# A change to a kernel

A Trainium2 kernel in raw Bass. Each change is traced through the code before it is run; then its result is given, and at the end why.

## The inputs

From the reference program:

~~~python
kernel_name = 'mk_flamingo_gated_d2_seqx_r4_f47b0b'
~~~

The reference program's inputs, by name, type and shape:

~~~text
x: float32 [8, 256, 256]
ctx_1024: float32 [8, 77, 256]
g_xattn: float32 [2]
g_ffn: float32 [2]
L0_xattn_Wq: float32 [256, 256]
L0_xattn_Wk: float32 [256, 256]
L0_xattn_Wv: float32 [256, 256]
L0_xattn_Wo: float32 [256, 256]
L0_ffn_wg: float32 [256, 8]
L0_ffn_w1: float32 [8, 256, 1024]
L0_ffn_b1: float32 [8, 1024]
L0_ffn_w2: float32 [8, 1024, 256]
L0_ffn_b2: float32 [8, 256]
L1_xattn_Wq: float32 [256, 256]
L1_xattn_bq: float32 [256]
L1_xattn_Wk: float32 [256, 256]
L1_xattn_bk: float32 [256]
L1_xattn_Wv: float32 [256, 256]
L1_xattn_bv: float32 [256]
L1_xattn_Wo: float32 [256, 256]
L1_xattn_bo: float32 [256]
L1_ffn_clip_x: float32 [1]
L1_ffn_clip_down: float32 [1]
L1_ffn_w_gate: float32 [704, 256]
L1_ffn_w_up: float32 [704, 256]
L1_ffn_w_down: float32 [256, 704]
~~~

## The kernel

This version passes the check below. Parts that the changes do not touch are left out, as marked.

~~~python
from contextlib import ExitStack
import numpy as np
import concourse.bass as bass
from concourse import mybir
F32 = mybir.dt.float32
BF16 = mybir.dt.bfloat16
U32 = mybir.dt.uint32
ALU = mybir.AluOpType
ACT = mybir.ActivationFunctionType
AX_X = mybir.AxisListType.X
ABSMAX = bass.bass_isa.ReduceOp.absmax
P = 128
B, TQ, D = 8, 256, 256
TC = 77
H, DH = 16, 16
DK = D // P
NT = B * TQ // P
E, F = 8, 1024
FK = F // P
CAP = B * TQ // E
SLOTS = E * CAP
I = 704
IK = (I + P - 1) // P
# ... lines 24 to 27 left out
QMAX = 127.0
# ... lines 29 to 35 stand in the diff
        self.parity = off % 2
        self.static = isinstance(i, int)
        self.n = 2 * i + off if self.static else i * 2 + off
    def shift(self, k):
        return Round(self.i, self.off + k, self.count)
    @property
    def valid(self):
        return not self.static or 0 <= self.n < self.count
    @property
    def half(self):
        return self.i + self.off // 2
class Stage:
    def __init__(self, sem, per):
        self.sem, self.per = sem, per
    def at(self, r, step=None):
        return r.n * self.per + (self.per if step is None else step)
def rounds(eng, body, count, first, last, lo, hi):
    for n in range(first, 2 * lo):
        body(Round(0, n, count))
    with eng.Fori(lo, hi) as i:
        body(Round(i, 0, count))
        body(Round(i, 1, count))
    for n in range(2 * hi, last + 1):
        body(Round(0, n, count))
def build(nc, a, out):
    with ExitStack() as ctx:
        def sb(name, shape, dt=F32):
            return ctx.enter_context(nc.sbuf_tensor(name, shape, dt))
        def sem(name):
            return ctx.enter_context(nc.semaphore(name))
        def stage(name, per):
            return Stage(sem(name), per)
        def carve(base, shapes):
            at, out = 0, []
            for shape in shapes:
                size = int(np.prod(shape))
                axes = "abcd"[:len(shape)]
                v = base[:, at:at + size]
                if len(shape) > 1:
                    v = v.rearrange(f"p ({' '.join(axes)}) -> p {' '.join(axes)}", **dict(zip(axes, shape)))
                out.append(v)
                at += size
# ... lines 78 to 87 stand in the diff
            (NT, D),
# ... lines 89 to 99 left out
        w0, = carve(w0b, [(4, DK, D)])
# ... lines 101 to 105 left out
        ctxT = sb("ctxT", [P, DK, B * TC])
        ctxb = sb("ctxb", [P, 2, DK, TC])
        wg = sb("wg", [P, DK, E])
        ident = sb("ident", [P, P])
# ... lines 110 to 113 left out
        headmask = sb("headmask", [P, P // DH])
        iota8 = sb("iota8", [P, E])
        iotaT = sb("iotaT", [P, TQ])
        mhalf = sb("mhalf", [P, 2])
        epsc = sb("epsc", [P, 2])
# ... lines 119 to 121 left out
        gates4 = sb("gates4", [P, 4])
# ... lines 123 to 133 left out
        st = sb("st", [P, 2, 6])
        mv = sb("mv", [P, 2, 2])
        vare = sb("vare", [P, 2])
        nmean = sb("nmean", [P, 2])
        nmr = sb("nmr", [P, 2])
        rstd = sb("rstd", [P, 2])
        st2 = sb("st2", [P, 2, 6])
        mv2 = sb("mv2", [P, 2, 2])
        vare2 = sb("vare2", [P, 2])
        nmean2 = sb("nmean2", [P, 2])
        nmr2 = sb("nmr2", [P, 2])
# ... lines 145 to 151 stand in the diff
        topi = sb("topi", [P, 2, 8], U32)
        eidx = sb("eidx", [P, 2, 2])
        ntop = sb("ntop", [P, 2])
        mask = sb("mask", [P, 2, 2, E], BF16)
# ... lines 156 to 168 stand in the diff
        b2 = sb("b2", [P, 2, D])
        dsp = sb("dsp", [P, 2, CAP // P, D])
        dspT = sb("dspT", [P, 2, DK, CAP])
# ... lines 172 to 196 left out
        wqs = (wq0[:], as_wq(ctxT[:].rearrange("p k s -> p (k s)")), as_wq(xn2[:].rearrange("p u t d -> p (u t d)")))
# ... lines 198 to 203 stand in the diff
            "x0", "x1", "w0", "w1a", "ctxT", "small", "b1", "bias", "dft", "idft", "corrm", "wdft", "wnat0", "wnat1", "wnat2")}
# ... lines 205 to 209 left out
        scat = [[sem(f"scattered_{u}{t}") for t in range(2)] for u in range(2)]
        stored = [sem(f"expert_rows_stored_{u}") for u in range(2)]
        gath = [sem(f"gathered_{t % 2}{t // 2}") for t in range(NT)]
        outs = sem("out_stored")
        passed = sem("waits_passed")
# ... lines 215 to 231 stand in the diff
        x2s, ln3, rs3, ap3, x2b = stage("x2", 2), stage("ln3_statistics", 4), stage("ln3_rstd", 4), stage("ln3", 2), stage("x2_bias", 1)
        pXH, eXH, pQF, pr = stage("xn_spectrum", 1), stage("xn_spectrum_copied", 1), stage("q_spectrum", 1), stage("spectra_products", 4)
        pCO, tk, tx, pWT, eWT, pWF, eWF = (stage("correlation", 1), stage("delays", 16), stage("delays_exp", 1), stage("delays_transposed", 1),
# ... lines 235 to 237 left out
        ln4, rs4, ap4, mx4 = stage("ln4_statistics", 4), stage("ln4_rstd", 4), stage("ln4", 2), stage("ln4_max", 1)
# ... lines 239 to 253 left out
        def alone(eng):
            eng.sem_inc(passed, 1)
        def load_gu(eng, m):
            eng.dma_start(wnat[:, 0:IK - 1, :], a["wgu"][m, 0:P * (IK - 1), :].rearrange("(m p) d -> p m d", p=P)).then_inc(ld[f"wnat{m}"], 16)
            eng.dma_start(wnat[0:TAIL, IK - 1, :], a["wgu"][m, P * (IK - 1):I, :]).then_inc(ld[f"wnat{m}"], 16)
        @block.sync
        def _(sp):
            xv = a["x"].rearrange("(t p) d -> p t d", p=P)
            sp.dma_start(x[:, 0:4, :], xv[:, 0:4, :]).then_inc(ld["x0"], 16)
            sp.dma_start(ctxT[:], a["ctxT"]).then_inc(ld["ctxT"], 16)
            sp.dma_start(w0[:], a["w0"]).then_inc(ld["w0"], 16)
            sp.dma_start(x[:, 4:NT, :], xv[:, 4:NT, :]).then_inc(ld["x1"], 16)
# ... lines 266 to 271 stand in the diff
                sp.dma_start(b2[:, e], a["b2"][e].partition_broadcast(P)).then_inc(ldb2[e], 16)
            sp.wait_ge(wtail, 1)
            load_gu(sp, 0)
            sp.dma_start(w1a[:], a["w1a"]).then_inc(ld["w1a"], 16)
            sp.dma_start(dft[:], a["dft"]).then_inc(ld["dft"], 16)
# ... lines 277 to 309 left out
        def _(gp):
            c = 0
            def const(ins):
                nonlocal c
                c += 1
                ins.then_inc(consts.sem, 1)
# ... lines 316 to 320 left out
            const(gp.memset(zeroc[:], 0.0))
            const(gp.memset(magicc[:], MAGIC))
# ... lines 323 to 335 stand in the diff
            gp.wait_ge(consts.sem, c)
            const(gp.affine_select(out=headmask[:], in_=headmask[:], compare_op=ALU.is_ge, fill=0.0, base=DH - 1, pattern=[[DH, P // DH]], channel_multiplier=-1))
# ... lines 338 to 348 stand in the diff
                gp.tensor_tensor(v[:], m[:, :, 1], epsc[:], ALU.add).then_inc(rs.sem, 1)
                gp.wait_ge(rs.sem, rs.at(r, 2))
                if r.shift(-1).valid:
                    gp.wait_ge(ap.sem, ap.at(r.shift(-1)))
                gp.tensor_tensor(o[:], v[:], mhalf[:], ALU.pow).then_inc(rs.sem, 1)
                gp.wait_ge(rs.sem, rs.at(r, 3))
# ... lines 355 to 368 stand in the diff
                for t in range(2):
# ... lines 370 to 398 stand in the diff
            gp.wait_ge(wp, 5)
# ... lines 400 to 405 stand in the diff
                for t in range(lo, hi):
                    gp.indirect_dma_start(out=yg[:, t, :], out_offset=None, in_=yexp,
                                          in_offset=bass.IndirectOffsetOnAxis(ap=slotg[:, t:t + 1], axis=0)).then_inc(gath[t], 16)
# ... lines 409 to 450 left out
        def _(pe):
            ring = (ps[:, 4], ps[:, 5])
            def mm(o, l, r, k, n):
                return pe.matmul(o, l, r, start=(k == 0), stop=(k == n - 1))
            def k0():
                pe.wait_ge(ld["ctxT"], 16)
                pe.wait_ge(ld["w0"], 16)
                for c in range(DK):
                    for n in range(2):
                        cols = slice(n * B * TC // 2, (n + 1) * B * TC // 2)
# ... lines 461 to 487 stand in the diff
                pe.wait_ge(kb.sem, kb.at(r))
# ... lines 489 to 491 left out
                for h0, h1 in ((0, 6), (6, 8), (8, 12), (12, 16)):
                    c, n = h0 // 8, h0 // SH
                    ins = pe.matmul(ps[:, n, (h0 - n * SH) * TC:(h1 - n * SH) * TC], qT[:, r.parity, c, t * P:(t + 1) * P],
                                    kbd[:, r.parity, c, h0 - 8 * c:h1 - 8 * c, :].rearrange("p h k -> p (h k)"), start=True, stop=True)
                ins.then_inc(pS.sem, 1)
# ... lines 497 to 520 stand in the diff
                turn(2)
# ... lines 522 to 537 stand in the diff
                    ins = pe.transpose(ps[:, 7, k * P:(k + 1) * P], ao[:, t, k * P:(k + 1) * P], ident[:])
                ins.then_inc(pOT.sem, 1)
            def project(r, t):
                pe.wait_ge(eOT.sem, eOT.at(r, t + 1))
                if t and r.shift(-1).valid:
                    pe.wait_ge(sl.sem, sl.at(r.shift(-1), 1))
                if not t and r.shift(-1).valid:
                    pe.wait_ge(gx.sem, gx.at(r.shift(-1)))
                if t and not r.shift(-1).valid:
                    pe.wait_ge(x1s.sem, x1s.at(r, 1))
                for k in range(DK):
# ... lines 549 to 555 stand in the diff
                    elif r.shift(1).valid:
                        pe.wait_ge(eOT.sem, eOT.at(r.shift(1), 1))
                    for k in range(DK):
                        ins = pe.transpose(ps[:, 7, k * P:(k + 1) * P], xn2[:, r.parity, t, k * P:(k + 1) * P], ident[:])
                    ins.then_inc(pX2.sem, 1)
# ... lines 561 to 565 left out
            def positions(r):
# ... lines 567 to 577 left out
            def body(r):
# ... lines 579 to 597 left out
                if p.valid:
# ... lines 599 to 605 stand in the diff
            pe.wait_ge(ld["dft"], 16)
            def kv_time(r):
                pe.wait_ge(cb2.sem, cb2.at(r))
# ... lines 609 to 667 left out
            def turn_gu(m, first):
                pe.wait_ge(wp, 5 * (m + 1))
                for k in range(DK):
                    dst = ps[:, 4 + k, 0:IK * P // 2].bitcast(BF16)
# ... lines 672 to 682 left out
            for g in range(2):
                pe.wait_ge(ewp, 3 + g)
                dst = ps[:, 4 + g, 0:3 * D // 2].bitcast(BF16).rearrange("p (m d) -> p m d", m=3)
# ... lines 686 to 762 left out
            def turn_x(r):
# ... lines 764 to 766 left out
                dst = ps[:, r.parity, 0:TQ].bitcast(BF16).rearrange("p (k s) -> p k s", k=DK)
# ... lines 768 to 801 left out
        def _(act):
            act.wait_ge(ld["small"], 48)
            act.activation(gates4[:], gates4[:], ACT.Tanh).then_inc(tan.sem, 1)
            act.activation(clips[:], clips[:], ACT.Exp, scale=-1.0).then_inc(tan.sem, 1)
            for n in range(4):
                act.wait_ge(pk0.sem, n + 1)
# ... lines 808 to 814 stand in the diff
                if r.shift(-1).valid:
                    act.wait_ge(pWO.sem, pWO.at(r.shift(-1), t + 1))
                act.copy(aoT[:, t].rearrange("p k s -> p (k s)"), ps[:, 7, 0:2 * P]).then_inc(eOT.sem, 1)
# ... lines 818 to 839 stand in the diff
                for t in range(2):
                    act.wait_ge(pX2.sem, pX2.at(r, t + 1))
# ... lines 842 to 852 stand in the diff
                    copy_out(p, 1)
                if b.valid:
                    copy_probs(b, 0)
# ... lines 856 to 861 stand in the diff
                    copy_router(p)
                if b.valid:
                    copy_probs(b, 1)
                if p.valid:
# ... lines 866 to 872 stand in the diff
                for m in range(2):
                    act.copy(KVF[:, r.n, m, :], ps[:, 2 + m, :]).then_inc(eKF.sem, 1)
            rounds(act, copy_kf, B, 0, B - 1, 1, B // 2)
            def gelu(r):
                if r.shift(-2).valid:
                    act.wait_ge(pG2.sem, pG2.at(r.shift(-2)))
                for f in range(FK):
                    act.wait_ge(pG1.sem, pG1.at(r, f // 2 + 1))
                    act.activation(hid[:, r.parity, f], ps[:, 2 + f // 2, (f % 2) * CAP:(f % 2 + 1) * CAP], ACT.Gelu_apprx_tanh,
                                   bias=b1[:, bass.ds(r.n * FK + f, 1)]).then_inc(gl.sem, 1)
# ... lines 883 to 896 left out
            for g in range(2):
                act.wait_ge(pwp, 5 + g)
                src = ps[:, 4 + g, 0:3 * D // 2].bitcast(BF16)
                if g == 0:
                    act.copy(wdT[:, 0:3].rearrange("p m d -> p (m d)"), src).then_inc(ewp, 1)
                else:
                    act.copy(wdT[:, 3:5].rearrange("p m d -> p (m d)"), src[:, 0:2 * D]).then_inc(ewp, 1)
                    act.copy(wdT[0:TAIL, 5], src[0:TAIL, 2 * D:3 * D]).then_inc(ewp, 1)
            act.wait_ge(pwp, 7)
            act.copy(dscale[:], ps[:, 2, 0:D]).then_inc(ewp, 1)
            def copy_xh(r):
                act.wait_ge(pXH.sem, pXH.at(r))
# ... lines 909 to 918 stand in the diff
                        act.wait_ge(pXH.sem, pXH.at(r.shift(-2)))
                    normalise_with(r, rs3, ap3, rstd, nmr, lambda t: xn[:, r.parity, t])
# ... lines 921 to 967 left out
            def quant_h(r):
# ... lines 969 to 974 left out
                if q.valid:
# ... lines 976 to 978 left out
                    act.activation(hq[:, q.parity, 0:HA], hr[:, q.parity, 0:HA], ACT.Identity, bias=nmagic[:]).then_inc(hqa.sem, 1)
# ... lines 980 to 1005 stand in the diff
                s = ps[:, 0:whole, 0:SH * TC].rearrange("p n (h k) -> p n h k", h=SH)
                s4 = ps[:, whole, 0:n * TC].rearrange("p (h k) -> p h k", h=n)
                dv.tensor_reduce(mx[:, t, 0:whole * SH].rearrange("p (n h) -> p n h", h=SH), s, AX_X, ALU.max)
# ... lines 1009 to 1019 stand in the diff
                v = ps[:, 6, 0:H * (DH + 1)].rearrange("p (h d) -> p h d", h=H)
                dv.reciprocal(rden[:, t], v[:, :, DH]).then_inc(nv.sem, 1)
# ... lines 1022 to 1024 left out
                dv.tensor_tensor(ao[:, t].rearrange("p (h d) -> p h d", h=H), v[:, :, 0:DH],
                                 rden[:, t][:, :, None].broadcast_to([P, H, DH]), ALU.mult).then_inc(nv.sem, 1)
            def residual1(r, t):
                dv.wait_ge(pWO.sem, pWO.at(r, t + 1))
# ... lines 1029 to 1040 stand in the diff
                lg = ps[:, 3, 0:2 * E].rearrange("p (t e) -> p t e", t=2)
                for t in range(2):
                    dv.max(top[:, t], lg[:, t]).then_inc(ga.sem, 1)
                dv.wait_ge(ga.sem, ga.at(r, 2))
# ... lines 1045 to 1062 left out
            def place(r):
                n = 0
                def step(ins):
                    nonlocal n
                    n += 1
                    ins.then_inc(sl.sem, 1)
                    dv.wait_ge(sl.sem, sl.at(r, n))
                dv.wait_ge(pLOC.sem, pLOC.at(r))
                dv.wait_ge(gx.sem, gx.at(r))
# ... lines 1072 to 1089 stand in the diff
                if b.valid:
# ... lines 1091 to 1106 left out
            dv.memset(wnat[TAIL:P, IK - 1, :], 1.0).then_inc(wtail, 1)
# ... lines 1108 to 1118 stand in the diff
            dv.wait_ge(ld["bias"], 64)
            def bias_kv(r):
                dv.wait_ge(pKV.sem, pKV.at(r))
# ... lines 1122 to 1125 left out
            def quantise(m, v, o):
                nr = v.shape[1]
# ... lines 1128 to 1144 left out
            def expert(r):
# ... lines 1146 to 1153 left out
                if q.valid:
                    dv.wait_ge(pG2.sem, pG2.at(q))
                    dv.wait_ge(ldb2[q.parity], 16 * (q.half + 1))
                    if q.shift(-2).valid:
                        dv.wait_ge(stored[q.parity], 16 * q.half)
# ... lines 1159 to 1180 stand in the diff
                    dv.wait_ge(pr.sem, pr.at(r.shift(-1)))
                q = ps[:, 6 + r.parity, :].rearrange("p (m d) -> p m d", m=2)
                dv.tensor_tensor(prod[:, 0:2], q, KVF[:, r.n, :, 0:D], ALU.mult).then_inc(pr.sem, 1)
                dv.tensor_tensor(prod[:, 2], q[:, 1], KVF[:, r.n, 0, 0:D], ALU.mult).then_inc(pr.sem, 1)
# ... lines 1185 to 1205 left out
            def step(ins):
                nonlocal n
                n += 1
                ins.then_inc(tk.sem, 1)
                dv.wait_ge(tk.sem, n)
# ... lines 1211 to 1240 left out
            def residual3(r):
                dv.wait_ge(pY.sem, pY.at(r))
                dv.wait_ge(x2b.sem, x2b.at(r))
                xv = x[:, bass.ds(r.n * 2, 2), :]
# ... lines 1245 to 1253 stand in the diff
                                 apply_absolute_value=True).then_inc(mx4.sem, 1)
# ... lines 1255 to 1398 left out
~~~

## The check

Each version is built for the chip and then run in the instruction-level simulator with its race detector on. The run must end, and the outputs must be finite and agree with the reference within bounds. A version can fail by a data race, a semaphore race, a deadlock, NaN or inf, wrong values, a read of memory that it has not written, or a refusal by the build. The simulator fills memory that was never written with NaN and refuses most reads of bytes that still belong to an earlier tile.

## Change 1, to the kernel above

~~~diff
--- before.py
+++ after.py
@@ -29,7 +29,12 @@
 MAGIC = 1.5 * 2.0 ** 23
 HA = 2
 SH = 6
-HG = 4
+TCP = 80
+HB, KB = 8, 16
+KC = TCP // KB
+NC = (H // HB) * KC
+GROUPS = ((0, 4), (4, 8), (8, NC))
+NG = len(GROUPS)
 class Round:
     def __init__(self, i, off, count):
         self.i, self.off, self.count = i, off, count
@@ -78,10 +83,12 @@
             assert at <= base.shape[1], (at, base.shape)
             return out
         pool = sb("pool", [P, 9 * 2048])
-        (kbd, prob, probT, k0T, xnT, qT, ao, aoT, x2T, zeros) = carve(pool, [
+        (kbd, prob, probT, k0T, xnT, qT, ao, aoT, x2T, zeros, vblk, vpk) = carve(pool, [
             (2, DK, P // DH, TC),
-            (2, H, TC), (2, H, P), (DK, B * TC), (DK, TQ), (2, DK, TQ), (2, D), (2, DK, P), (2, DK, P), (1024,)])
-        probT = probT[0:TC]
+            (2, H, TCP), (2, NC, P), (DK, B * TC), (DK, TQ), (2, DK, TQ), (2, D), (2, DK, P), (2, DK, P), (1024,),
+            (2, NC, HB, DH + 1),
+            (KC, B, 2, DH)])
+        v0s, = carve(vblk[0:TC].rearrange("p u c h d -> p (u c h d)"), [(HB, B, 2, DH)])
         (hid, yex, KVF, yg, wdTw) = carve(pool, [
             (2, FK, CAP), (2, CAP // P, D),
             (B, 2, 2 * D),
@@ -145,7 +152,6 @@
         rstd2 = sb("rstd2", [P, 2])
         xn = sb("xn", [P, 2, 2, D])
         xn2 = sb("xn2", [P, 2, 2, D])
-        v0 = sb("v0", [TC, 2, H, DH + 1])
         mx = sb("mx", [P, 2, H])
         rden = sb("rden", [P, 2, H])
         top = sb("top", [P, 2, 8])
@@ -156,13 +162,13 @@
         seen = sb("seen", [P, 2, E], BF16)
         seen1 = sb("seen1", [P, E])
         gexp = sb("gexp", [P, 2, E])
-        gsum = sb("gsum", [P, 2])
+        gsum = sb("gsum", [P, NT])
         lm = sb("lm", [P, 2, E])
         pos = sb("pos", [P, 2])
-        slot = sb("slot", [P, 2])
-        keep = sb("keep", [P, 2])
+        slot = sb("slot", [P, NT])
+        keep = sb("keep", [P, NT])
         skip = sb("skip", [P, 2])
-        grec = sb("grec", [P, 2])
+        grec = sb("grec", [P, NT])
         slots = sb("slots", [P, 2, 2], U32)
         slotg = sb("slotg", [P, NT], U32)
         gk = sb("gk", [P, NT])
@@ -198,6 +204,7 @@
         wqd = wqs[2].rearrange("p m d -> p (m d)")[:, 0:2 * I].rearrange("p (h i) -> p h i", h=2)
         wnd = wnat[:].rearrange("p m d -> p (m d)")[:, 0:2 * I].rearrange("p (h i) -> p h i", h=2)
         ps = ctx.enter_context(nc.psum_tensor("ps", [P, 8, 512], F32))
+        vdram = nc.dram_tensor("values_by_head", [HB, TCP, B * 2 * DH], F32, kind="Internal").ap()
         disp = nc.dram_tensor("dispatched", [SLOTS, D], F32, kind="Internal").ap()
         yexp = nc.dram_tensor("expert_rows", [SLOTS, D], F32, kind="Internal").ap()
         ld = {n: sem("loaded_" + n) for n in (
@@ -215,17 +222,20 @@
         wtail = sem("weights_tail_set")
         consts = stage("consts_ready", 1)
         tan = stage("gates_tanh", 1)
-        ln1, rs1 = stage("ln1", 6), stage("ln1_rstd", 2)
-        cb, kb = stage("ctx_batch_copied", 1), stage("keys_block_diagonal", 1)
+        ln1, rs1, ap1 = stage("ln1_statistics", 4), stage("ln1_rstd", 4), stage("ln1", 2)
+        kb, vb = stage("keys_block_diagonal", 1), stage("values_block_diagonal", 1)
+        pV, eV = sem("values_product"), sem("values_copied")
+        vpad, vst, vld, vones = sem("values_padded"), sem("values_stored"), sem("values_loaded"), sem("value_ones")
         pk0, ek0 = stage("k0T_product", 1), stage("k0T_copied", 1)
-        pA, eA = stage("xT_v_q_product", 3), stage("xT_v_q_copied", 3)
+        pA, eA = stage("xT_q_product", 2), stage("xT_q_copied", 2)
         pS, ms, ex = stage("scores", 2), stage("scores_less_max", 4), stage("probabilities", 2)
-        pPT, ePT, pAV = stage("prob_transposed", 8), stage("probT_copied", 8), stage("attended", 2)
+        pPT, ePT, pAV = stage("prob_transposed", 2 * NG), stage("probT_copied", 2 * NG), stage("attended", 2)
         nv = stage("attended_normalised", 4)
         pOT, eOT, pWO, x1s = stage("ao_transposed", 2), stage("aoT_copied", 2), stage("ao_projected", 2), stage("x1", 2)
-        ln2, rs2 = stage("ln2", 6), stage("ln2_rstd", 2)
+        ln2, rs2, ap2 = stage("ln2_statistics", 4), stage("ln2_rstd", 4), stage("ln2", 2)
         pX2, eX2, pLG = stage("x2_transposed", 2), stage("x2T_copied", 2), stage("router_logits", 1)
-        ga, gx, pLOC, sl = stage("chosen", 9), stage("gate_exp", 2), stage("positions", 1), stage("slots_known", 11)
+        ga, gx, pLOC, sl = stage("chosen", 9), stage("gate_exp", 2), stage("positions", 1), stage("slots_known", 6)
+        bulk = sem("gates_and_slots")
         pD, eD = stage("dsp_transposed", 1), stage("dspT_copied", 1)
         pG1, gl, pG2, ye = stage("hidden_product", 4), stage("hidden_gelu", 8), stage("expert_product", 1), stage("expert_rows", 1)
         cb2, pKV, eKV, pKF, eKF = stage("ctx_batch2", 1), stage("kv_product", 1), stage("kv_biased", 1), stage("kv_spectrum", 1), stage("kv_spectrum_copied", 2)
@@ -266,6 +276,11 @@
             for dst, src in ((wg[:], a["wg"]), (gates4[:], a["gates"].partition_broadcast(P)), (clips[:], a["clips"].partition_broadcast(P))):
                 sp.dma_start(dst, src).then_inc(ld["small"], 16)
             sp.dma_start(b1[:], a["b1"]).then_inc(ld["b1"], 16)
+            sp.wait_ge(eV, B)
+            sp.dma_start(vdram[:, 0:TC, :].rearrange("h k n -> k h n"), v0s.rearrange("k h b g d -> k h (b g d)")).then_inc(vst, 16)
+            sp.wait_ge(vpad, 16)
+            sp.wait_ge(vst, 16)
+            sp.dma_start(vpk.rearrange("p c b g d -> p c (b g d)"), vdram.rearrange("h (k c) n -> (h k) c n", c=KC)).then_inc(vld, 16)
             for e in range(2):
                 sp.dma_start(w1[:, e], a["w1"][e]).then_inc(ldw1[e], 16)
                 sp.dma_start(w2[:, e], a["w2"][e]).then_inc(ldw2[e], 16)
@@ -323,13 +338,14 @@
             const(gp.memset(nmagic[:], -MAGIC))
             const(gp.memset(onesf[:], 1.0))
             const(gp.memset(onesb[:], 1.0))
-            const(gp.memset(v0[:], 1.0))
+            const(gp.memset(prob, 0.0))
             const(gp.memset(seen[:], 0.0))
             const(gp.iota(iota8[:], [[1, E]], base=0, channel_multiplier=0, allow_small_or_imprecise_dtypes=True))
             const(gp.iota(iotaT[:], [[1, TQ]], base=0, channel_multiplier=0, allow_small_or_imprecise_dtypes=True))
             gp.wait_ge(consts.sem, c)
             for e in range(SLOTS * D // (P * 1024)):
                 gp.dma_start(disp.rearrange("(e p t) d -> e p (t d)", p=P, t=4)[e], zeros[:]).then_inc(zeroed, 16)
+            gp.dma_start(vdram[:, TC:TCP, :], zeros[0:HB, 0:(TCP - TC) * B * 2 * DH].rearrange("h (k n) -> h k n", k=TCP - TC)).then_inc(vpad, 16)
             const(gp.affine_select(out=ident[:], in_=ident[:], compare_op=ALU.not_equal, fill=1.0, base=0, pattern=[[-1, P]], channel_multiplier=1))
             const(gp.affine_select(out=trib[:], in_=onesb[:], compare_op=ALU.is_ge, fill=0.0, base=0, pattern=[[1, P]], channel_multiplier=-1))
             const(gp.affine_select(out=headmask[:], in_=headmask[:], compare_op=ALU.is_ge, fill=0.0, base=0, pattern=[[-DH, P // DH]], channel_multiplier=1))
@@ -338,11 +354,6 @@
             const(gp.tensor_copy(identb[:], ident[:]))
             assert c == CONSTS
             gp.wait_ge(consts.sem, c)
-            def rstd_of(r, ln, rs, step, m, v, o):
-                gp.wait_ge(ln.sem, ln.at(r, step))
-                gp.tensor_tensor(v[:], m[:, :, 1], epsc[:], ALU.add).then_inc(rs.sem, 1)
-                gp.wait_ge(rs.sem, rs.at(r, 1))
-                gp.tensor_tensor(o[:], v[:], mhalf[:], ALU.pow).then_inc(rs.sem, 1)
             def scales_of(r, ln, rs, ap, m, v, o, nm, nr):
                 gp.wait_ge(ln.sem, ln.at(r, 4))
                 gp.tensor_tensor(nm[:], zeroc[:], m[:, :, 0], ALU.subtract).then_inc(rs.sem, 1)
@@ -355,14 +366,19 @@
                 gp.tensor_tensor(nr[:], nm[:], o[:], ALU.mult).then_inc(rs.sem, 1)
             def keys(r):
                 if r.shift(-2).valid:
-                    gp.wait_ge(pA.sem, pA.at(r.shift(-2), 2))
-                gp.tensor_copy(ctxb[:, r.parity], ctxT[:, :, bass.ds(r.n * TC, TC)]).then_inc(cb.sem, 1)
-                if r.shift(-2).valid:
                     gp.wait_ge(pS.sem, pS.at(r.shift(-2)))
                 for k in range(DK):
                     ins = gp.tensor_tensor(kbd[:, r.parity, k], k0T[:, k, None, bass.ds(r.n * TC, TC)].broadcast_to([P, P // DH, TC]),
                                            headmask[:, :, None].broadcast_to([P, P // DH, TC]), ALU.mult)
                 ins.then_inc(kb.sem, 1)
+            def values(r):
+                if r.shift(-2).valid:
+                    gp.wait_ge(pAV.sem, pAV.at(r.shift(-2)))
+                for g in range(2):
+                    ins = gp.tensor_tensor(vblk[:, r.parity, g * KC:(g + 1) * KC, :, 0:DH],
+                                           vpk[:, :, r.n, g, None, :].broadcast_to([P, KC, HB, DH]),
+                                           headmask[:, None, :, None].broadcast_to([P, KC, HB, DH]), ALU.mult)
+                ins.then_inc(vb.sem, 1)
             def scatter(r):
                 gp.wait_ge(sl.sem, sl.at(r))
                 alone(gp)
@@ -370,29 +386,37 @@
                     gp.indirect_dma_start(out=disp, out_offset=bass.IndirectOffsetOnAxis(ap=slots[:, r.parity, t:t + 1], axis=0),
                                           in_=xn2[:, r.parity, t, :], in_offset=None, bounds_check=SLOTS - 1,
                                           oob_is_err=False).then_inc(scat[r.parity][t], 16)
-            gp.wait_ge(ld["ctxT"], 16)
+            scales_of(Round(0, 0, B), ln1, rs1, ap1, mv, vare, rstd, nmean, nmr)
             gp.wait_ge(ek0.sem, 4)
-            rstd_of(Round(0, 0, B), ln1, rs1, 4, mv, vare, rstd)
             keys(Round(0, 0, B))
-            rstd_of(Round(0, 1, B), ln1, rs1, 4, mv, vare, rstd)
+            scales_of(Round(0, 1, B), ln1, rs1, ap1, mv, vare, rstd, nmean, nmr)
+            gp.wait_ge(vld, 16)
+            for u in range(2):
+                ins = gp.tensor_copy(vblk[:, u, :, :, DH], headmask[:, None, :].broadcast_to([P, NC, HB]))
+            ins.then_inc(vones, 1)
+            gp.wait_ge(vones, 1)
+            values(Round(0, 0, B))
+            def ctx2(r):
+                if r.shift(-2).valid:
+                    gp.wait_ge(pKV.sem, pKV.at(r.shift(-2)))
+                gp.tensor_copy(ctxb[:, r.parity], ctxT[:, :, bass.ds(r.n * TC, TC)]).then_inc(cb2.sem, 1)
+            ctx2(Round(0, 0, B))
+            ctx2(Round(0, 1, B))
             gp.wait_ge(zeroed, 16 * (SLOTS * D // (P * 1024)))
             def body(r):
                 if r.shift(1).valid:
                     keys(r.shift(1))
-                if r.shift(-1).valid:
-                    rstd_of(r.shift(-1), ln2, rs2, 4, mv2, vare2, rstd2)
+                    values(r.shift(1))
+                if r.shift(-1).valid:
+                    scales_of(r.shift(-1), ln2, rs2, ap2, mv2, vare2, rstd2, nmean2, nmr2)
                 if r.shift(2).valid:
-                    rstd_of(r.shift(2), ln1, rs1, 4, mv, vare, rstd)
+                    scales_of(r.shift(2), ln1, rs1, ap1, mv, vare, rstd, nmean, nmr)
                 if r.shift(-1).valid:
                     scatter(r.shift(-1))
             rounds(gp, body, B, 0, B, 1, 3)
-            def ctx2(r):
-                if r.shift(-2).valid:
-                    gp.wait_ge(pKV.sem, pKV.at(r.shift(-2)))
-                else:
-                    gp.wait_ge(pA.sem, pA.at(Round(0, B - 1, B), 2))
-                gp.tensor_copy(ctxb[:, r.parity], ctxT[:, :, bass.ds(r.n * TC, TC)]).then_inc(cb2.sem, 1)
-            rounds(gp, ctx2, B, 0, B - 1, 1, B // 2)
+            with gp.Fori(1, B // 2) as i:
+                ctx2(Round(i, 0, B))
+                ctx2(Round(i, 1, B))
             gp.wait_ge(tan.sem, 2)
             gp.wait_ge(ld["bias"], 64)
             gp.tensor_scalar(bo[:], bo[:], gates4[:, 1:2], None, ALU.mult).then_inc(bosc, 1)
@@ -400,6 +424,7 @@
             load_gu(gp, 1)
             gp.wait_ge(wp, 10)
             gp.dma_start(wnd, a["wd"].rearrange("(h p) i -> p h i", p=P)).then_inc(ld["wnat2"], 16)
+            gp.wait_ge(bulk, 5)
             for u in range(2):
                 gp.wait_ge(stored[u], 16 * (E // 2))
             def gather(lo, hi):
@@ -461,27 +486,27 @@
                         for k in range(DK):
                             ins = mm(ps[:, 2 * c + n, 0:B * TC // 2], w0[:, 1, k, c * P:(c + 1) * P], ctxT[:, k, cols], k, DK)
                         ins.then_inc(pk0.sem, 1)
+            def v0():
+                for b in range(B):
+                    for k in range(DK):
+                        ins = mm(ps[0:TC, 4 + b // 2, (b % 2) * D:(b % 2 + 1) * D], ctxT[:, k, b * TC:(b + 1) * TC], w0[:, 2, k], k, DK)
+                    if b % 2:
+                        ins.then_inc(pV, 1)
             def proj(r):
-                pe.wait_ge(ln1.sem, ln1.at(r))
+                pe.wait_ge(ap1.sem, ap1.at(r))
                 prev = r.shift(-1)
                 if prev.valid:
-                    pe.wait_ge(ePT.sem, ePT.at(prev, 3))
+                    pe.wait_ge(ePT.sem, ePT.at(prev, 2))
                 for t in range(2):
                     for k in range(DK):
-                        ins = pe.transpose(ring[0][:, k * TQ + t * P:k * TQ + (t + 1) * P], xn[:, r.parity, t, k * P:(k + 1) * P], ident[:])
-                ins.then_inc(pA.sem, 1)
-                pe.wait_ge(cb.sem, cb.at(r))
-                if r.shift(-2).valid:
-                    pe.wait_ge(eOT.sem, eOT.at(r.shift(-2), 2))
-                for k in range(DK):
-                    ins = mm(ps[0:TC, 7, 0:D], ctxb[:, r.parity, k], w0[:, 2, k], k, DK)
+                        ins = pe.transpose(ring[1][:, k * TQ + t * P:k * TQ + (t + 1) * P], xn[:, r.parity, t, k * P:(k + 1) * P], ident[:])
                 ins.then_inc(pA.sem, 1)
                 pe.wait_ge(eA.sem, eA.at(r, 1))
                 if prev.valid:
-                    pe.wait_ge(ePT.sem, ePT.at(prev, 4))
+                    pe.wait_ge(ePT.sem, ePT.at(prev, 3))
                 for c in range(DK):
                     for k in range(DK):
-                        ins = mm(ring[1][:, c * TQ:(c + 1) * TQ], w0[:, 0, k, c * P:(c + 1) * P], xnT[:, k], k, DK)
+                        ins = mm(ring[0][:, c * TQ:(c + 1) * TQ], w0[:, 0, k, c * P:(c + 1) * P], xnT[:, k], k, DK)
                 ins.then_inc(pA.sem, 1)
             def scores(r, t):
                 pe.wait_ge(eA.sem, eA.at(r))
@@ -497,24 +522,27 @@
             def attend(r, t):
                 pe.wait_ge(ex.sem, ex.at(r, t + 1))
                 def turn(g):
-                    if g >= 2:
-                        pe.wait_ge(ePT.sem, ePT.at(r, 4 * t + g - 1))
-                    elif t:
-                        if r.shift(1).valid:
-                            pe.wait_ge(eA.sem, eA.at(r.shift(1), 1 + 2 * g))
-                        else:
-                            pe.wait_ge(ePT.sem, ePT.at(r, 3 + g))
-                    elif r.shift(-1).valid:
-                        pe.wait_ge(ePT.sem, ePT.at(r.shift(-1), 7 + g))
+                    n = r.shift(1)
+                    if g == 2:
+                        pe.wait_ge(ePT.sem, ePT.at(r, NG * t + 1))
+                    elif not t and r.shift(-1).valid:
+                        pe.wait_ge(ePT.sem, ePT.at(r.shift(-1), NG + 2 + g))
+                    elif not t:
+                        pe.wait_ge(eA.sem, eA.at(r))
+                    elif n.valid:
+                        pe.wait_ge(eA.sem, eA.at(n, 1 + g))
                     else:
-                        pe.wait_ge(eA.sem, eA.at(r))
-                    for h in range(HG):
-                        ins = pe.transpose(ring[g % 2][0:TC, h * P:(h + 1) * P], prob[:, t, g * HG + h], ident[:])
+                        pe.wait_ge(ePT.sem, ePT.at(r, 2 + g))
+                    blocks = [prob[:, t, h:h + HB].rearrange("p h k -> p (h k)") for h in range(0, H, HB)]
+                    for c in range(*GROUPS[g]):
+                        o = c - GROUPS[g][0]
+                        ins = pe.transpose(ring[(g + t) % 2][:, o * P:(o + 1) * P], blocks[c // KC][:, c % KC::KC], ident[:])
                     ins.then_inc(pPT.sem, 1)
                 def values(g):
-                    pe.wait_ge(ePT.sem, ePT.at(r, 4 * t + g + 1))
-                    for h in range(g * HG, (g + 1) * HG):
-                        ins = pe.matmul(ps[:, 6, h * (DH + 1):(h + 1) * (DH + 1)], probT[:, t, h], v0[:, r.parity, h], start=True, stop=True)
+                    pe.wait_ge(ePT.sem, ePT.at(r, NG * t + g + 1))
+                    for c in range(*GROUPS[g]):
+                        n = HB * (DH + 1)
+                        ins = mm(ps[:, 6, c // KC * n:(c // KC + 1) * n], probT[:, t, c], vblk[:, r.parity, c].rearrange("p h d -> p (h d)"), c % KC, KC)
                     return ins
                 turn(0)
                 turn(1)
@@ -522,16 +550,12 @@
                 p = r if t else r.shift(-1)
                 if p.valid:
                     pe.wait_ge(nv.sem, nv.at(p, 2 if t else 4))
-                pe.wait_ge(eA.sem, eA.at(r, 2))
+                pe.wait_ge(vb.sem, vb.at(r))
                 values(0)
-                turn(3)
                 values(1)
-                values(2)
-                values(3).then_inc(pAV.sem, 1)
+                values(2).then_inc(pAV.sem, 1)
             def turn_out(r, t):
                 pe.wait_ge(nv.sem, nv.at(r, 2 * t + 2))
-                if t == 0 and r.shift(1).valid:
-                    pe.wait_ge(eA.sem, eA.at(r.shift(1), 2))
                 if t == 1 and r.shift(-1).valid:
                     pe.wait_ge(eX2.sem, eX2.at(r.shift(-1), 2))
                 for k in range(DK):
@@ -549,7 +573,7 @@
                     ins = mm(ps[:, 3, 0:D], aoT[:, t, k], w0[:, 3, k], k, DK)
                 ins.then_inc(pWO.sem, 1)
             def router(r):
-                pe.wait_ge(ln2.sem, ln2.at(r))
+                pe.wait_ge(ap2.sem, ap2.at(r))
                 for t in range(2):
                     if t == 1:
                         pe.wait_ge(eX2.sem, eX2.at(r, 1))
@@ -599,7 +623,9 @@
                     positions(p)
             pe.wait_ge(consts.sem, CONSTS)
             k0()
+            v0()
             pe.wait_ge(ek0.sem, 4)
+            pe.wait_ge(eV, B)
             pe.wait_ge(ld["small"], 48)
             rounds(pe, body, B, -1, B, 1, 3)
             pe.wait_ge(ld["w1a"], 16)
@@ -808,7 +834,7 @@
                 act.copy(k0T[:, n // 2, (n % 2) * B * TC // 2:(n % 2 + 1) * B * TC // 2], ps[:, n, 0:B * TC // 2]).then_inc(ek0.sem, 1)
             def probs(r, t):
                 act.wait_ge(ms.sem, ms.at(r, 2 * t + 2))
-                v = prob[:, t].rearrange("p h k -> p (h k)")
+                v = prob[:, t, :, 0:TC]
                 act.activation(v, v, ACT.Exp).then_inc(ex.sem, 1)
             def copy_out(r, t):
                 act.wait_ge(pOT.sem, pOT.at(r, t + 1))
@@ -818,22 +844,32 @@
             def copy_probs(r, t):
                 if r.shift(-1).valid:
                     act.wait_ge(pAV.sem, pAV.at(r.shift(-1), t + 1))
-                for g in range(4):
-                    act.wait_ge(pPT.sem, pPT.at(r, 4 * t + g + 1))
-                    act.copy(probT[:, t, g * HG:(g + 1) * HG].rearrange("k h s -> k (h s)"), ps[0:TC, 4 + g % 2, :]).then_inc(ePT.sem, 1)
+                for g, (lo, hi) in enumerate(GROUPS):
+                    act.wait_ge(pPT.sem, pPT.at(r, NG * t + g + 1))
+                    act.copy(probT[:, t, lo:hi].rearrange("p c s -> p (c s)"), ps[:, 4 + (g + t) % 2, 0:(hi - lo) * P]).then_inc(ePT.sem, 1)
             def copy_proj(r):
                 act.wait_ge(pA.sem, pA.at(r, 1))
                 if r.shift(-1).valid:
-                    act.wait_ge(pA.sem, pA.at(r.shift(-1), 3))
-                act.copy(xnT[:].rearrange("p k s -> p (k s)"), ps[:, 4, :]).then_inc(eA.sem, 1)
+                    act.wait_ge(pA.sem, pA.at(r.shift(-1), 2))
+                act.copy(xnT[:].rearrange("p k s -> p (k s)"), ps[:, 5, :]).then_inc(eA.sem, 1)
                 act.wait_ge(pA.sem, pA.at(r, 2))
                 if r.shift(-2).valid:
-                    act.wait_ge(pAV.sem, pAV.at(r.shift(-2)))
-                act.copy(v0[:, r.parity, :, 0:DH], ps[0:TC, 7, 0:D].rearrange("k (h d) -> k h d", h=H)).then_inc(eA.sem, 1)
-                act.wait_ge(pA.sem, pA.at(r, 3))
-                if r.shift(-2).valid:
                     act.wait_ge(pS.sem, pS.at(r.shift(-2)))
-                act.mul(qT[:, r.parity].rearrange("p k s -> p (k s)"), ps[:, 5, :], DH ** -0.5).then_inc(eA.sem, 1)
+                act.mul(qT[:, r.parity].rearrange("p k s -> p (k s)"), ps[:, 4, :], DH ** -0.5).then_inc(eA.sem, 1)
+            def normalise_with(r, rs, ap, rr, nr, dst):
+                act.wait_ge(rs.sem, rs.at(r))
+                for t in range(2):
+                    act.activation(dst(t), x[:, r.n * 2 + t, :], ACT.Identity, bias=nr[:, t:t + 1], scale=rr[:, t:t + 1]).then_inc(ap.sem, 1)
+            def norm1(r):
+                if r.shift(-2).valid:
+                    act.wait_ge(pA.sem, pA.at(r.shift(-2), 1))
+                normalise_with(r, rs1, ap1, rstd, nmr, lambda t: xn[:, r.parity, t])
+            def norm2(r):
+                if r.shift(-2).valid:
+                    for t in range(2):
+                        act.wait_ge(scat[r.parity][t], 16 * r.half)
+                    act.wait_ge(pX2.sem, pX2.at(r.shift(-2)))
+                normalise_with(r, rs2, ap2, rstd2, nmr2, lambda t: xn2[:, r.parity, t])
             def copy_router(r):
                 if r.shift(-1).valid:
                     act.wait_ge(pLG.sem, pLG.at(r.shift(-1)))
@@ -842,11 +878,9 @@
                     act.copy(x2T[:, t].rearrange("p k s -> p (k s)"), ps[:, 7, 0:2 * P]).then_inc(eX2.sem, 1)
             def gate(r):
                 act.wait_ge(ga.sem, ga.at(r, 5))
-                if r.shift(-1).valid:
-                    act.wait_ge(sl.sem, sl.at(r.shift(-1)))
                 for t in range(2):
                     act.activation(gexp[:, t], ps[:, 3, t * E:(t + 1) * E], ACT.Exp, bias=ntop[:, t:t + 1],
-                                   accum_out=gsum[:, t:t + 1]).then_inc(gx.sem, 1)
+                                   accum_out=gsum[:, bass.ds(r.n * 2 + t, 1)]).then_inc(gx.sem, 1)
             def body(r):
                 b, p, n = r, r.shift(-1), r.shift(1)
                 if p.valid:
@@ -856,6 +890,8 @@
                     probs(b, 1)
                 if n.valid:
                     copy_proj(n)
+                if p.valid:
+                    norm2(p)
                 if b.valid:
                     copy_out(b, 0)
                 if p.valid:
@@ -866,7 +902,10 @@
                     gate(p)
                 if n.valid:
                     probs(n, 0)
+                if r.shift(2).valid:
+                    norm1(r.shift(2))
             act.wait_ge(consts.sem, CONSTS)
+            norm1(Round(0, 0, B))
             rounds(act, body, B, -1, B, 1, 3)
             def copy_kf(r):
                 act.wait_ge(pKF.sem, pKF.at(r))
@@ -909,10 +948,6 @@
                 if r.shift(-2).valid:
                     act.wait_ge(pQF.sem, pQF.at(r.shift(-2)))
                 act.copy(xh[:, r.parity].rearrange("p k s -> p (k s)"), ps[:, r.parity, :]).then_inc(eXH.sem, 1)
-            def normalise_with(r, rs, ap, rr, nr, dst):
-                act.wait_ge(rs.sem, rs.at(r))
-                for t in range(2):
-                    act.activation(dst(t), x[:, r.n * 2 + t, :], ACT.Identity, bias=nr[:, t:t + 1], scale=rr[:, t:t + 1]).then_inc(ap.sem, 1)
             def spectra(r):
                 if r.valid:
                     if r.shift(-2).valid:
@@ -980,26 +1015,20 @@
             rounds(act, quant_h, B, 0, B, 2, B // 2)
         @block.vector
         def _(dv):
-            def layer_norm(r, ln, rs, s, m, rr, src, dst, free=None):
+            def statistics(r, ln, rs, s, m):
+                if r.shift(-1).valid:
+                    dv.wait_ge(rs.sem, rs.at(r.shift(-1)))
                 alone(dv)
                 for t in range(2):
-                    dv.bn_stats(s[:, t], src(t)).then_inc(ln.sem, 1)
+                    dv.bn_stats(s[:, t], tile_of(r, t)).then_inc(ln.sem, 1)
                 dv.wait_ge(ln.sem, ln.at(r, 2))
                 alone(dv)
                 for t in range(2):
                     dv.bn_aggr(m[:, t], s[:, t]).then_inc(ln.sem, 1)
-                if free:
-                    free()
-                dv.wait_ge(rs.sem, rs.at(r))
-                for t in range(2):
-                    dv.tensor_scalar(dst(t), src(t), m[:, t, 0:1], rr[:, t:t + 1], ALU.subtract, ALU.mult).then_inc(ln.sem, 1)
             def tile_of(r, t):
                 return x[:, r.n * 2 + t, :]
             def norm1(r):
-                def free():
-                    if r.shift(-2).valid:
-                        dv.wait_ge(pA.sem, pA.at(r.shift(-2), 1))
-                layer_norm(r, ln1, rs1, st, mv, rstd, lambda t: tile_of(r, t), lambda t: xn[:, r.parity, t], free)
+                statistics(r, ln1, rs1, st, mv)
             def less_max(r, t):
                 dv.wait_ge(pS.sem, pS.at(r, t + 1))
                 whole, n = H // SH, H % SH
@@ -1009,11 +1038,11 @@
                 dv.tensor_reduce(mx[:, t, whole * SH:H], s4, AX_X, ALU.max).then_inc(ms.sem, 1)
                 dv.wait_ge(ms.sem, ms.at(r, 2 * t + 1))
                 if r.shift(-1).valid:
-                    dv.wait_ge(pPT.sem, pPT.at(r.shift(-1), 4 * t + 4))
-                dv.tensor_tensor(prob[:, t, 0:whole * SH].rearrange("p (n h) k -> p n h k", h=SH), s,
+                    dv.wait_ge(pPT.sem, pPT.at(r.shift(-1), NG * (t + 1)))
+                dv.tensor_tensor(prob[:, t, 0:whole * SH, 0:TC].rearrange("p (n h) k -> p n h k", h=SH), s,
                                  mx[:, t, 0:whole * SH].rearrange("p (n h) -> p n h", h=SH)[:, :, :, None].broadcast_to([P, whole, SH, TC]),
                                  ALU.subtract)
-                dv.tensor_tensor(prob[:, t, whole * SH:H], s4, mx[:, t, whole * SH:H][:, :, None].broadcast_to([P, n, TC]),
+                dv.tensor_tensor(prob[:, t, whole * SH:H, 0:TC], s4, mx[:, t, whole * SH:H][:, :, None].broadcast_to([P, n, TC]),
                                  ALU.subtract).then_inc(ms.sem, 1)
             def normalise(r, t):
                 dv.wait_ge(pAV.sem, pAV.at(r, t + 1))
@@ -1029,12 +1058,7 @@
                 dv.scalar_tensor_tensor(tile_of(r, t), ps[:, 3, 0:D], gates4[:, 0:1], tile_of(r, t), ALU.mult, ALU.add).then_inc(x1s.sem, 1)
             def norm2(r):
                 dv.wait_ge(x1s.sem, x1s.at(r))
-                def free():
-                    if r.shift(-2).valid:
-                        for t in range(2):
-                            dv.wait_ge(scat[r.parity][t], 16 * r.half)
-                        dv.wait_ge(pX2.sem, pX2.at(r.shift(-2)))
-                layer_norm(r, ln2, rs2, st2, mv2, rstd2, lambda t: tile_of(r, t), lambda t: xn2[:, r.parity, t], free)
+                statistics(r, ln2, rs2, st2, mv2)
             def choose(r):
                 dv.wait_ge(pLG.sem, pLG.at(r))
                 alone(dv)
@@ -1072,18 +1096,14 @@
                 lo = ps[:, 3, 0:2 * E].rearrange("p (t e) -> p t e", t=2)
                 step(dv.tensor_tensor(lm[:], lo, mask[:, r.parity], ALU.mult))
                 step(dv.tensor_reduce(pos[:], lm[:], AX_X, ALU.add))
-                step(dv.scalar_tensor_tensor(slot[:], eidx[:, r.parity], float(CAP), pos[:], ALU.mult, ALU.add))
-                step(dv.tensor_scalar(keep[:], pos[:], float(CAP), None, ALU.is_le))
-                step(dv.tensor_scalar(skip[:], keep[:], -2.0 * SLOTS, 2.0 * SLOTS - 1, ALU.mult, ALU.add))
+                at = bass.ds(r.n * 2, 2)
+                step(dv.scalar_tensor_tensor(slot[:, at], eidx[:, r.parity], float(CAP), pos[:], ALU.mult, ALU.add))
+                step(dv.tensor_scalar(keep[:, at], pos[:], float(CAP), None, ALU.is_le))
+                step(dv.tensor_scalar(skip[:], keep[:, at], -2.0 * SLOTS, 2.0 * SLOTS - 1, ALU.mult, ALU.add))
                 if r.shift(-2).valid:
                     for t in range(2):
                         dv.wait_ge(scat[r.parity][t], 16 * r.half)
-                step(dv.tensor_tensor(slots[:, r.parity], slot[:], skip[:], ALU.add))
-                step(dv.tensor_scalar(slot[:], slot[:], -1.0, float(SLOTS - 1), ALU.add, ALU.min))
-                step(dv.tensor_copy(slotg[:, bass.ds(r.n * 2, 2)], slot[:]))
-                step(dv.reciprocal(grec[:], gsum[:]))
-                step(dv.tensor_scalar(grec[:], grec[:], gates4[:, 2:3], None, ALU.mult))
-                step(dv.tensor_tensor(gk[:, bass.ds(r.n * 2, 2)], grec[:], keep[:], ALU.mult))
+                step(dv.tensor_tensor(slots[:, r.parity], slot[:, at], skip[:], ALU.add))
                 assert n == sl.per
             def body(r):
                 b, p, n = r, r.shift(-1), r.shift(1)
@@ -1108,11 +1128,21 @@
             dv.wait_ge(ld["x0"], 16)
             norm1(Round(0, 0, B))
             norm1(Round(0, 1, B))
+            for b in range(B):
+                dv.wait_ge(pV, b // 2 + 1)
+                dv.tensor_copy(v0s[:, :, b], ps[0:TC, 4 + b // 2, (b % 2) * D:(b % 2 + 1) * D].rearrange("k (g h d) -> k h g d", g=2, h=HB)).then_inc(eV, 1)
             dv.wait_ge(tan.sem, 2)
             dv.wait_ge(consts.sem, CONSTS)
             dv.wait_ge(ld["x1"], 16)
             less_max(Round(0, 0, B), 0)
             rounds(dv, body, B, 0, B, 1, 3)
+            dv.tensor_scalar(slot[:], slot[:], -1.0, float(SLOTS - 1), ALU.add, ALU.min).then_inc(bulk, 1)
+            dv.reciprocal(grec[:], gsum[:]).then_inc(bulk, 1)
+            dv.wait_ge(bulk, 2)
+            dv.tensor_copy(slotg[:], slot[:]).then_inc(bulk, 1)
+            dv.tensor_scalar(grec[:], grec[:], gates4[:, 2:3], None, ALU.mult).then_inc(bulk, 1)
+            dv.wait_ge(bulk, 4)
+            dv.tensor_tensor(gk[:], grec[:], keep[:], ALU.mult).then_inc(bulk, 1)
             dv.tensor_scalar(clips[:], clips[:], QMAX, QMAX, ALU.mult, ALU.add).then_inc(sch, 1)
             dv.wait_ge(sch, 1)
             dv.reciprocal(clipr[:], clips[:]).then_inc(sch, 1)
@@ -1159,22 +1189,12 @@
                     dv.tensor_tensor(yex[:, q.parity], ps[:, 6 + q.parity, :].rearrange("p (t d) -> p t d", t=2),
                                      b2[:, q.parity][:, None, :].broadcast_to([P, 2, D]), ALU.add).then_inc(ye.sem, 1)
             rounds(dv, expert, E, 0, E + 1, 2, 4)
-            def statistics(r, ln, s, m):
-                alone(dv)
-                for t in range(2):
-                    dv.bn_stats(s[:, t], tile_of(r, t)).then_inc(ln.sem, 1)
-                dv.wait_ge(ln.sem, ln.at(r, 2))
-                alone(dv)
-                for t in range(2):
-                    dv.bn_aggr(m[:, t], s[:, t]).then_inc(ln.sem, 1)
             def residual2(r):
                 for t in range(2):
                     dv.scalar_tensor_tensor(tile_of(r, t), yg[:, r.n * 2 + t, :], gk[:, bass.ds(r.n * 2 + t, 1)], tile_of(r, t),
                                             ALU.mult, ALU.add).then_inc(x2s.sem, 1)
                 dv.wait_ge(x2s.sem, x2s.at(r))
-                if r.shift(-1).valid:
-                    dv.wait_ge(rs3.sem, rs3.at(r.shift(-1)))
-                statistics(r, ln3, st, mv)
+                statistics(r, ln3, rs3, st, mv)
             def products(r):
                 dv.wait_ge(pQF.sem, pQF.at(r))
                 if r.shift(-1).valid:
@@ -1245,9 +1265,7 @@
                 dv.scalar_tensor_tensor(xv, ps[:, 4 + r.parity, :].rearrange("p (t d) -> p t d", t=2), gates4[:, 1:2], xv,
                                         ALU.mult, ALU.add).then_inc(x3s.sem, 1)
                 dv.wait_ge(x3s.sem, x3s.at(r))
-                if r.shift(-1).valid:
-                    dv.wait_ge(rs4.sem, rs4.at(r.shift(-1)))
-                statistics(r, ln4, st2, mv2)
+                statistics(r, ln4, rs4, st2, mv2)
             def largest(r):
                 dv.wait_ge(ap4.sem, ap4.at(r))
                 dv.tensor_reduce(amax[:, bass.ds(r.n * 2, 2)], yg[:, bass.ds(r.n * 2, 2), :], AX_X, ALU.max,
~~~

### Trace

1. The diff, hunk by hunk.
 - Constants: TCP=80, HB=8, KB=16, KC=5, NC=10, GROUPS (0,4),(4,8),(8,10), NG=3.
 - Pool: prob padded, probT reshaped, vblk and vpk added, v0s laid over vblk. The v0 tensor goes; gsum, slot, keep and grec become [P,16].
 - DRAM `vdram` is added. Semaphores: ln1/rs1/ap1, ln2/rs2/ap2, vb, pV, eV, vpad, vst, vld, vones, bulk; sl drops from 11 to 6, pA/eA from 3 to 2, pPT/ePT from 8 to 6.
 - sync: a round trip of the values through DRAM. gpsimd: memset of prob, pad DMA, `scales_of`, `values`, early `ctx2`, wait on bulk.
 - tensor: `v0()`, proj with swapped ring banks, regrouped attend, one wait gone from turn_out, router on ap2.
 - scalar: padded exp, three probT copies, norm1/norm2, gate without its sl wait.
 - vector: statistics only, v0s copies, shorter place, bulk arithmetic after the loop.

2. Pool space: 2464+2560+2560+1232+512+1024+512+512+512+1024+2720+1280 = 16912, under 18432. v0s takes 8*8*2*16 = 2048 of vblk's 2720 columns. Both fit.

3. Do layouts agree? The transpose input is `blocks[c // KC][:, c % KC::KC]`: 640 columns, step 5, giving 128. Column j is head j//16, key 5*(j%16)+c. The load uses `"h (k c) n -> (h k) c n"`, so partition h*16+k, slice c, is key 5k+c. PSUM columns are split `k (g h d) -> k h g d`, head g*8+h, and `values` writes g into chunks 5g to 5g+4 under headmask (p//16 equals h). Numerator and ones column (headmask) agree with `v[:, :, DH]`.

4. Are the pads finite? Keys 77 to 79 of prob are set by `gp.memset(prob, 0.0)`, and exp and subtraction stop at TC. The vector and tensor engines wait on CONSTS before use. vdram rows 77 to 79 come from zeros[0:8, 0:768] after the gp wait on consts; rows 0 to 76 from v0s. sync waits vpad 16 and vst 16 before loading. Every byte of vpk is written; the const count is unchanged.

5. v0s shares bytes with vblk: can gpsimd overwrite it early? gp waits `vld` 16, issued after `vst` 16. That closes it. The Trainium skill's DMA page says the full increment means the data has landed; each of these semaphores carries one DMA.

6. `v0()` PSUM: b=0..7 uses banks 4 to 7, two per bank at columns 0 and 256. The second group's start clears bits of a finished group only. pV counts 1 to 4 after each full bank, and the vector engine waits b//2+1, so no bank is written and read together. tensor waits eV 8 before the rounds.

7. Start-up cycle? dv: statistics(0), then statistics(1) waits rs1>=4. gp: scales_of(0) gives 4, then ek0 4, keys(0), scales_of(1) waits ln1>=8 and ap1>=2. act: k0T copies, then norm1(0) after rs1 4 gives ap1 2. PE runs k0 and v0 without needing these. dv then copies values, eV reaches 8, sync stores and loads, gp passes vld. No cycle.

8. Ring waits in a middle round. Banks for t=0: 4,5,4 (ePT 1,2,3); t=1: 5,4,5 (ePT 4,5,6). proj(n) writes bank 5 after ePT 2 and bank 4 after ePT 3. t=1 turn(0) in bank 5 waits eA(n,1), turn(1) in bank 4 waits eA(n,2). Next t=0: turn(0) waits ePT 5 (bank 4), turn(1) waits 6 (bank 5). turn(2) waits NG*t+1, the group in its own bank. First round uses eA(r); last round t=1 uses ePT 2 and 3. All match, and copy_probs reads 4+(g+t)%2.

9. Accumulation in bank 6: chunks 0 to 4 fill columns 0 to 135, 5 to 9 fill 136 to 271. Chunk 5's start comes after chunk 4 has ended. By the Trainium skill's PSUM page, start clears bits, not data, so the first half survives.

10. Buffer reuse. probT waits pAV(r-1,t+1); prob waits pPT 3 or 6 of r-1; xnT waits pA(r-1,2); qT waits pS(r-2); vblk waits pAV(r-2); xn waits pA(r-2,1). norm2 waits scat 16*half and pX2(r-2). For i=1, off -1: half is 0 and pX2's target is 0, harmless.

11. turn_out lost its eA wait on bank 7. Proj no longer writes bank 7. The previous turn_out(p,1) is covered by project's eOT(p,2), if project(p,1) precedes; that order in the PE body is left out. router waits eOT of the next round, and turn_out t=1 waits eX2.

12. Statistics: dv waits rs(r-1) before touching st and mv. gp waits ap(r-1) before rewriting rstd, and nmr comes later still. nmean is read only by gp, whose read ended before ln(r) could reach 4. x(p) for norm2 is ordered x1s, ln2, rs2. The act norm2(p) sits after copy_proj(n) and before copy_out(b,0); what it needs from PE, project(p,1), needs copy_out(p,1) from act, which is earlier. gp's values(n) needs pAV(p), already a predecessor of x1(p). No cycle on the printed lines.

13. place: lm, pos, slot, keep, skip, slots are 6, equal to sl.per; step 1 is still lm, which project waits on. gate lost its sl wait, which guarded gsum; gsum now has its own column per tile, and gexp is act's alone, rewritten behind the wait on ga, which dv raises after place's gx wait. ntop's rewrite follows place's gx wait. bulk: 2 incs, wait 2, 2 more, wait 4, then 5; gp waits 5 before gathers read slotg. gk's reader residual2 uses gathered rows, whose DMAs follow bulk 5.

14. Early ctx2(0), (1): ctxT's own wait is removed, but ek0 4 follows PE's wait on it, so the read is ordered. ctxb is no longer read by proj. Does PE now overtake place(7), which reads bank 3? KF banks 2 and 3 follow eKV, which the vector engine produces after place(7). The bank of kv_time is left out; a write to bank 3 there would be exposed. KVF and yg over the old pool follow PE's loop, which consumed kb and vb.

15. Operand shapes: the values product has free dims 5,8,16 on all three operands; prob output 2,6,77; GpSimd touches SBUF only. Legal as printed.

16. Forecast: no fault follows from the printed lines. The riskiest new access is vblk written over v0s, closed by `gp.wait_ge(vld, 16)`; the remaining doubt is the early cb2 with kv_time's unprinted bank, and the unprinted body orders. A pass is expected.

Verdict before the run: it passes the check (chance of passing: 80 in 100).

### Result

The version passed the check.

## Why change 1 passed

A near version deadlocked:

~~~text
DeadlockException: Deadlock detected!
simulate(): machine quiescent with 11 timeline(s) still parked — deadlock:
  Core 0: ACT waits for SP, SP waits for DVE, DVE waits for PL, PL waits for ACT.
  The program has branches, so an instruction said to be still to come may never run.
  Core 0: ACT is stuck at I-2617 (Activation, kernel.py:830): loaded_small (Sem105) is 0 and must be >= 48. SP I-61 (DMACopy, kernel.py:282) would add 16, but comes 4 instructions after I-56, where SP is stuck; 2 more instructions would add to it.
[cut]
~~~

From that version to this one:

~~~diff
--- before.py
+++ after.py
@@ -273,4 +273,8 @@
             sp.dma_start(ctxT[:], a["ctxT"]).then_inc(ld["ctxT"], 16)
             sp.dma_start(w0[:], a["w0"]).then_inc(ld["w0"], 16)
+            sp.dma_start(x[:, 4:NT, :], xv[:, 4:NT, :]).then_inc(ld["x1"], 16)
+            for dst, src in ((wg[:], a["wg"]), (gates4[:], a["gates"].partition_broadcast(P)), (clips[:], a["clips"].partition_broadcast(P))):
+                sp.dma_start(dst, src).then_inc(ld["small"], 16)
+            sp.dma_start(b1[:], a["b1"]).then_inc(ld["b1"], 16)
             sp.wait_ge(eV, B)
             sp.dma_start(vdram[:, 0:TC, :].rearrange("h k n -> k h n"), v0s.rearrange("k h b g d -> k h (b g d)")).then_inc(vst, 16)
@@ -278,8 +282,4 @@
             sp.wait_ge(vst, 16)
             sp.dma_start(vpk.rearrange("p c b g d -> p c (b g d)"), vdram.rearrange("h (k c) n -> (h k) c n", c=KC)).then_inc(vld, 16)
-            sp.dma_start(x[:, 4:NT, :], xv[:, 4:NT, :]).then_inc(ld["x1"], 16)
-            for dst, src in ((wg[:], a["wg"]), (gates4[:], a["gates"].partition_broadcast(P)), (clips[:], a["clips"].partition_broadcast(P))):
-                sp.dma_start(dst, src).then_inc(ld["small"], 16)
-            sp.dma_start(b1[:], a["b1"]).then_inc(ld["b1"], 16)
             for e in range(2):
                 sp.dma_start(w1[:, e], a["w1"][e]).then_inc(ldw1[e], 16)
@@ -387,6 +387,6 @@
                                           in_=xn2[:, r.parity, t, :], in_offset=None, bounds_check=SLOTS - 1,
                                           oob_is_err=False).then_inc(scat[r.parity][t], 16)
+            scales_of(Round(0, 0, B), ln1, rs1, ap1, mv, vare, rstd, nmean, nmr)
             gp.wait_ge(ek0.sem, 4)
-            scales_of(Round(0, 0, B), ln1, rs1, ap1, mv, vare, rstd, nmean, nmr)
             keys(Round(0, 0, B))
             scales_of(Round(0, 1, B), ln1, rs1, ap1, mv, vare, rstd, nmean, nmr)
~~~

The start-up order of four queues holds it. The rule comes from the code: each engine passes its waits in program order, so a producer queued behind a wait cannot run before it.

In the near version the message gives ACT → SP → DVE → PL → ACT. ACT is stuck on `loaded_small` at 0, needing 48, and this stands before the k0T copies. SP had those loads behind `sp.wait_ge(eV, B)`, and that is where it is stuck: the message has SP waiting for DVE, and of the waits ahead of those loads only eV is raised by DVE. DVE reaches the v0s copies only after `norm1(Round(0, 1, B))`, which waits for rs1 at 4. The Pool queue had `gp.wait_ge(ek0.sem, 4)` ahead of the `scales_of(Round(0, 0, B), ...)` that makes rs1 4, and ek0 comes from ACT. The message names only the semaphore ACT waits on; the other three are read from the code.

This version issues the small loads before the eV wait, which removes ACT's dependence on SP's later progress. It also calls `scales_of` for round 0 before the ek0 wait: that needs ln1 at 4 and no ap1, so rs1 reaches 4 without ACT. PE supplies pV after waits on the constants, ctxT and w0 only, and the Pool queue finishes the constants before its ek0 wait. Read from the code, either move breaks the reported ring; each alone is not run.

On a chip. No chip run of this version is shown, and a pass in the simulator leaves that open.

The trace in hindsight. The forecast was right. Step 7 decided it: it put "scales_of(0) gives 4, then ek0 4" in order, one of the two cuts. It missed the other: ACT's `act.wait_ge(ld["small"], 48)` and the small loads standing ahead of `sp.wait_ge(eV, B)`, so its start-up walk left out the edge at which ACT was reported stuck. Step 11 rested on the left-out PE body order, step 14 on the unprinted bank of kv_time, and part of step 13 on the unprinted order of the ntop rewrite. The pass answers these doubts for the simulator's check only.

To carry over. When a change puts a wait on another engine's result into a DMA-issuing queue, list the loads queued behind it and follow each load's first consumer back to that wait. Do the same for a compute queue's statistics placed behind a copy's semaphore.
